# A change to a kernel

A Trainium2 kernel in raw Bass. Each change is traced through the code before it is run; then its result is given, and at the end why.

## The inputs

The reference program's inputs, by name, type and shape:

~~~text
x: float32 [16, 64, 128, 128]
L0_conv_bias: float32 [1, 64, 1, 1]
L0_conv_up_filter: float32 [12, 12]
L0_conv_dn_filter: float32 [12, 12]
L1_conv_ln1_w: float32 [1, 64, 1, 1]
L1_conv_ln1_b: float32 [1, 64, 1, 1]
L1_conv_pw1_w: float32 [128, 64]
L1_conv_pw1_b: float32 [128]
L1_conv_dw_w: float32 [128, 1, 3, 3]
L1_conv_dw_b: float32 [128]
L1_conv_sca_w: float32 [64, 64]
L1_conv_sca_b: float32 [64]
L1_conv_pw2_w: float32 [64, 64]
L1_conv_pw2_b: float32 [64]
L1_conv_ln2_w: float32 [1, 64, 1, 1]
L1_conv_ln2_b: float32 [1, 64, 1, 1]
L1_conv_pw3_w: float32 [128, 64]
L1_conv_pw3_b: float32 [128]
L1_conv_pw4_w: float32 [64, 64]
L1_conv_pw4_b: float32 [64]
L1_conv_beta1: float32 [1, 64, 1, 1]
L1_conv_beta2: float32 [1, 64, 1, 1]
~~~

## The kernel

This version passes the check below. Parts that the changes do not touch are left out, as marked.

~~~python
from contextlib import ExitStack
import concourse.bass as bass
from concourse import mybir
F32 = mybir.dt.float32
F32R = mybir.dt.float32r
BF16 = mybir.dt.bfloat16
I32 = mybir.dt.int32
ALU = mybir.AluOpType
ACT = mybir.ActivationFunctionType
AX = mybir.AxisListType
P = 128
UP = 2 * P
# ... lines 13 to 16 left out
SLOPE = 0.2
# ... lines 18 to 20 left out
def build(nc, x, bias, up_filter, dn_filter, ln1_w, ln1_b, pw1_w, pw1_b, dw_w, dw_b, sca_w, sca_b,
          pw2_w, pw2_b, ln2_w, ln2_b, pw3_w, pw3_b, pw4_w, pw4_b, beta1, beta2, out):
    B, C, H, W = x.shape
    assert (C, H, W) == (64, P, P) and tuple(up_filter.shape) == (TAPS, TAPS)
    IMGS = B * C
    STEPS = IMGS // 2
    HW = H * W
    HALF = HW // 2
    CHUNK_ROWS = 16
    CHUNKS = H // CHUNK_ROWS
    BLOCK_ROWS = 4
# ... lines 32 to 37 stand in the diff
    l0_half = l0_out.rearrange("n (s r) w -> s n (r w)", s=2)
    out_half = out.rearrange("b c (s r) w -> s (b c) (r w)", s=2)
    with ExitStack() as ctx:
        def sb(name, shape, dt=F32):
            return ctx.enter_context(nc.sbuf_tensor(name, shape, dt))
        def sem(name):
            return ctx.enter_context(nc.semaphore(name))
        bank = [ctx.enter_context(nc.psum_tensor(f"bank{i}", [P, 512], F32)) for i in range(8)]
# ... lines 46 to 63 left out
        BAND = 2 * UP
        tap_of = sb("tap_of", [P, BAND], I32)
        res = sb("res", [P, HALF])
        gate = sb("gate", [P, HALF])
        split = sb("split", [P, 2, CHUNK_ROWS + 2, W + 2], F32R)
        paired = sb("paired", [P, 2, CHUNK_ROWS + 2, W + 2], F32R)
        masked = gate[:, 0:PAIRS * BAND].rearrange("p (t o) -> p t o", t=PAIRS)
        t_out = sb("t_out", [P, 2, 2, N])
        part = sb("part", [P, 4, 2, N], F32R)
        tapped = gate[:, PAIRS * BAND:PAIRS * BAND + 9 * P].rearrange("p (t o) -> p t o", t=9)
# ... lines 74 to 81 stand in the diff
            for d in dims.values():
                n *= d
            at = used.get(id(home), 0)
            used[id(home)] = at + n
# ... lines 86 to 100 stand in the diff
        band2 = gate[:, 0:PAIRS * 2 * UP].rearrange("p (s o) -> p s o", s=PAIRS)
        used.clear()
        PADW = W + 6
        raw2 = work(res_home, "p (s m w) -> p s m w", s=2, m=4, w=W)
        x_pad = work(res_home, "p (s m w) -> p s m w", s=2, m=4, w=PADW)
        z_pad = work(res_home, "p (s q r m w) -> p s q r m w", s=2, q=2, r=2, m=4, w=PADW)
        y2 = work(res_home, "p (s m w) -> p s m w", s=2, m=4, w=W)
        rawc = sb("rawc", [P, 2, CHUNK_ROWS + 2, W])
        masked2 = rawc[:, :, :, :].rearrange("p s r w -> p (s r w)")[:, 0:PAIRS * UP].rearrange(
            "p (t o) -> p t o", t=PAIRS)
        bias_bc = rawc[:, :, :, :].rearrange("p s r w -> p (s r w)")[:, PAIRS * UP:PAIRS * UP + IMGS].rearrange(
            "p (b c) -> p b c", b=B)
        w_hi = sb("w_hi", [P, 9, P], F32R)
# ... lines 114 to 117 left out
        t_gate2 = sb("t_gate2", [P, 2, N])
# ... lines 119 to 156 left out
        vector_landed = sem("vector_landed")
        tap_index = sem("tap_index")
        dve_prep = sem("dve_prep")
        pool_prep = sem("pool_prep")
        taps_ready = sem("taps_ready")
        corr_ready = sem("corr_ready")
# ... lines 163 to 180 stand in the diff
        y_stored = [sem(f"y_stored{i}") for i in range(2)]
        rank_known = sem("rank_known")
        g_bands = sem("g_bands")
        g_chain = sem("g_chain")
        g_landed = [sem(f"g_landed{i}") for i in range(2)]
        g_zeroed = sem("g_zeroed")
# ... lines 187 to 193 left out
        pe_prep = sem("pe_prep")
# ... lines 195 to 236 left out
        tgate2_ready = sem("tgate2_ready")
        gate2_ready = sem("gate2_ready")
        pw4_done = sem("pw4_done")
        sum_ready = sem("sum_ready")
        outb_ready = sem("outb_ready")
        out_stored = [sem(f"out_stored{i}") for i in range(2)]
# ... lines 243 to 248 stand in the diff
            for g in range(8):
                step(g, g // 2, g % 4, live(g))
            with eng.Fori(2, STEPS // 4) as i:
                for k in range(4):
                    step(i * 4 + k, i * 2 + k // 2, k, [True] * lags)
            for g in range(STEPS, STEPS + lags - 1):
                step(g, g // 2, g % 4, live(g))
# ... lines 256 to 264 left out
        def by_rank(eng, separable, general):
            eng.wait_ge(rank_known, 1)
            flag = eng.value_load(is_rank1[0:1, 0:1], min_val=0, max_val=1)
            with eng.If(flag > 0):
                separable()
            with eng.Else():
                general()
# ... lines 272 to 288 left out
        PIECES = ((0, 6), (6, 12), (12, CHUNK_ROWS + 2))
        PIECE_AT = ((0,), (1,), (2,), ())
        def ln2_index(b):
            return 2 * b if not (isinstance(b, int) and b == B) else 2 * B - 1
        @block.sync
        def _(sp):
            for f, src in enumerate((up_filter, dn_filter)):
# ... lines 296 to 299 left out
            def load(u, slot, wait):
                if wait:
                    sp.wait_ge(x_biased, u - 1)
                sp.dma_start(raw[:, slot, :, :], x_rows[:, bass.ds(u * 4, 4), :]).then_inc(x_landed[slot], 16)
            def store(u, slot):
                sp.wait_ge(y_ready, u * 2 + 2)
                sp.dma_start(l0_rows[:, bass.ds(u * 4, 4), :], y[:, slot, :, :]).then_inc(y_stored[slot], 16)
            def load_chunk(b, c, slot, wait=True):
# ... lines 308 to 315 left out
                lo = 1 if c == 0 else 0
                n = CHUNK_ROWS + 2 - lo - (1 if c == CHUNKS - 1 else 0)
                row = 0 if c == 0 else c * CHUNK_ROWS - 1
                for s in range(2):
                    sp.dma_start(rawc[64 * s:64 * s + 64, slot, lo:lo + n, :],
# ... lines 321 to 330 left out
            def separable():
# ... lines 332 to 340 left out
                load_first(x_biased, True)
# ... lines 342 to 345 left out
            def general():
                def unit(u, slot, now, before):
                    if now:
                        if not (isinstance(u, int) and u < 2):
# ... lines 350 to 360 left out
            by_rank(sp, separable, general)
# ... lines 362 to 369 left out
            def load_res(b, q):
                if not (isinstance(b, int) and b == 0):
# ... lines 372 to 385 left out
            def batch(b, conv, tail, nxt):
                def stages(*parts):
                    for q in parts if nxt else ():
                        load_stage(b + 1, q)
                def stores(*parts):
                    for q in parts if tail else ():
                        store_out(b - 1, q)
                def residuals(*parts):
                    for q in parts if conv else ():
# ... lines 395 to 427 left out
        def _(pool):
            for lo, n, base, step, per_row in ((0, UP, PAD_LO + 1, -1, 2), (UP, P, PAD_LO, -2, 1),
                                               (UP + P, P, P + PAD_LO, -2, 1)):
                pool.iota(tap_of[:, lo:lo + n], [[step, n]], base=base,
                          channel_multiplier=per_row).then_inc(tap_index, 1)
            pool.iota(diag_of[:, :], [[-1, P]], base=0, channel_multiplier=1).then_inc(tap_index, 1)
            for n, at in enumerate(range(0, P, 32)):
                pool.wait_ge(tap_index, 4 + n)
                pool.iota(part_of[at:at + 32, :], [[0, P]], base=0, channel_multiplier=1).then_inc(tap_index, 1)
# ... lines 437 to 443 left out
            def prep(ins):
                made[0] += 1
                ins.then_inc(pool_prep, 1)
                pool.wait_ge(pool_prep, made[0])
# ... lines 448 to 461 left out
            for n, taps in enumerate(((0, 1, 2), (6, 7, 8), (0, 3, 6), (2, 5, 8), (0,), (2,), (6,), (8,))):
# ... lines 463 to 465 left out
            for at in (32, 64):
                prep(nc.gpsimd.tensor_copy(corr_o[:, at:at + 8], corr_o[:, 0:8]))
# ... lines 468 to 476 left out
            for dst, corners in ((edge_top, (4, 5)), (edge_bottom, (6, 7))):
                for at, n in zip((0, W - 1), corners):
                    prep(where(colsum[:, 0:1], n))
                    prep(nc.gpsimd.tensor_tensor(dst[:, at:at + 1], dst[:, at:at + 1], colsum[:, 0:1], ALU.add))
# ... lines 481 to 483 left out
            pool.wait_ge(filt_landed, 48)
            for b in range(1, B):
                pool.tensor_copy(bias_bc[:, b, :], bias_bc[:, 0, :]).then_inc(bias_spread, 1)
            if B > 1:
                pool.wait_ge(bias_spread, B - 1)
            bias_flat = bias_bc[:, :, :].rearrange("p b c -> p (b c)")
# ... lines 490 to 503 stand in the diff
                pool.wait_ge(g_zeroed, 2)
                def unit(u, slot, now, before):
                    pool.wait_ge(g_landed[slot], (u - slot) * 8 + 16)
                    if not (isinstance(u, int) and u < 2):
                        pool.wait_ge(g_up_done, u * 4 - 4)
                    pool.tensor_tensor(x_pad[:, slot, :, 3:3 + W], raw2[:, slot, :, :],
# ... lines 510 to 512 left out
            by_rank(pool, separable, general)
            pool.memset(split[:, :, :, 0:W + 2:W + 1].bitcast(F32), 0.0).then_inc(pads_zeroed, 1)
            pool.memset(paired[:, :, :, 0:W + 2:W + 1].bitcast(F32), 0.0).then_inc(pads_zeroed, 1)
            pool.wait_ge(pads_zeroed, 2)
            pool.memset(paired[C:P, :, CHUNK_ROWS + 1, :].bitcast(F32), 0.0).then_inc(pads_zeroed, 1)
            pool.wait_ge(pads_zeroed, 3)
            def split_lo(b, c, piece):
                slot, q = c % 2, b * CHUNKS + c
                lo, hi = PIECES[piece]
                if c == 0:
                    lo = max(lo, 1)
# ... lines 524 to 527 left out
                pool.tensor_tensor(split[C:P, slot, lo:hi, 1:W + 1], rawc[C:P, slot, lo:hi, :],
                                   split[C:P, slot, lo:hi, 1:W + 1], ALU.subtract).then_inc(split_done, 1)
                pool.wait_ge(split_done, q * len(PIECES) + piece + 1)
            def tail_lo(source, hi_ready, n, slot, done):
                pool.wait_ge(hi_ready, n + 1)
                pool.tensor_tensor(part[:, slot, 1, :], source, part[:, slot, 0, :],
                                   ALU.subtract).then_inc(done, 1)
# ... lines 535 to 548 left out
                    following = (b, i // BLOCKS + 1) if i < SPLIT_AT else (b + 1, 0)
                    if conv and i < SPLIT_AT or nxt and i >= SPLIT_AT:
                        for piece in PIECE_AT[i % BLOCKS]:
                            split_lo(*following, piece)
                    if tail and conv and 0 <= j - 1 < TAIL:
                        tail_lo(gate2[:, (j - 1) % 2, :], gate2_hi_ready, (b - 1) * TAIL + j - 1,
                                2 + (j - 1) % 2, gate2_parts)
# ... lines 556 to 611 stand in the diff
                                 start=True, stop=True).then_inc(pe_prep, 1)
            pe.wait_ge(corr_ready, 1)
            nc.tensor.matmul(bank[7][:, P:2 * P], corr_o[:, :], ident[:, :], start=True, stop=True)
            nc.tensor.matmul(bank[7][:, 2 * P:3 * P], w_nat[:, 1, :, :].rearrange("p a c -> p (a c)"),
                             ident[:, :], start=True, stop=True)
            for n, dst in ((2, bank[7][:, 3 * P:3 * P + C]), (3, bank[7][:, 3 * P + C:4 * P]), (4, bank[4][:, 0:C])):
                mm = nc.tensor.matmul(dst, w_nat[0:C, n, :, :].rearrange("p a c -> p (a c)"),
                                      ident[0:C, 0:C], start=True, stop=True)
# ... lines 620 to 626 stand in the diff
                def unit(u, slot, now, before):
                    if now:
                        pe.wait_ge(g_biased, u + 1)
                        for q in range(2):
                            for h in range(2):
                                acc = bank[2 * q + h]
                                if not (isinstance(u, int) and u < 1):
                                    pe.wait_ge(g_z_ready, u * 4 - 3 + 2 * q + h)
                                taps = range(q, PAIRS, 2)
                                for t in taps:
                                    at = 3 + (t + q - 6) // 2
                                    mm = nc.tensor.matmul(acc[:, :], band2[:, t, h * P:(h + 1) * P],
                                                          x_pad[:, slot, :, at:at + W],
                                                          start=(t == q), stop=(t == taps[-1]))
                                mm.then_inc(g_up_done, 1)
                    if before:
                        pe.wait_ge(g_z_ready, u * 4)
                        if not (isinstance(u, int) and u < 2):
                            pe.wait_ge(g_y_ready, u - 1)
                        n = 0
                        for t in range(PAIRS):
                            q = (t + 1) % 2
                            at = 3 + (t - 5 - q) // 2
                            for h in range(2):
                                mm = nc.tensor.matmul(bank[4][:, :], band2[:, t, UP + h * P:UP + (h + 1) * P],
                                                      z_pad[:, 1 - slot, q, h, :, at:at + W],
                                                      start=(n == 0), stop=(n == 2 * PAIRS - 1))
                                n += 1
                        mm.then_inc(g_down_done, 1)
                each_unit(pe, unit, True)
            by_rank(pe, separable, general)
            def conv_block(b, i):
# ... lines 659 to 666 left out
                if not (isinstance(b, int) and b == 0 and i < 3):
                    pe.wait_ge(gate_done, n - (1, 1, 4)[i] if i < 3 else n - 2)
                acc = bank[i % 3]
                def window(tile, t):
                    lo = BLOCK_ROWS * j + t // 3
                    return tile[:, slot, lo:lo + BLOCK_ROWS, t % 3:t % 3 + W]
                for t in range(3):
                    nc.tensor.matmul(acc[:, :], w_lo_pair[:, t, :], window(paired, t), start=(t == 0),
                                     stop=False, skip_group_check=True)
                nc.tensor.matmul(acc[:, :], w_lo_col[:, :], col_pair[:, slot, BLOCK_ROWS * j:BLOCK_ROWS * (j + 1), :],
                                 start=False, stop=False, skip_group_check=True)
                nc.tensor.matmul(acc[:, :], w_lo_last[:, :], window(paired, 8), start=False,
                                 stop=False, skip_group_check=True)
                nc.tensor.matmul(acc[:, :].rearrange("p (r w) -> p r w", w=W)[:, :, 0:W:W - 1],
                                 corr_part[:, :], edge_cols[:, :, :], start=False, stop=False,
                                 skip_group_check=True)
                if i == 0:
                    nc.tensor.matmul(acc[:, 0:W], corr_part[:, :], edge_top[:, :], start=False,
                                     stop=False, skip_group_check=True)
                if i == SLOTS - 1:
                    nc.tensor.matmul(acc[:, N - W:N], corr_part[:, :], edge_bottom[:, :],
                                     start=False, stop=False, skip_group_check=True)
                for t in range(9):
                    mm = nc.tensor.matmul(acc[:, :], w_hi[:, t, :], window(split, t), start=False,
                                          stop=(t == 8), skip_group_check=True)
                mm.then_inc(conv_done, 1)
# ... lines 693 to 699 left out
            def three_terms(acc, w, data):
                nc.tensor.matmul(acc[:, :], w[:, 1, :], data[:, 0, :], start=True, stop=False)
                nc.tensor.matmul(acc[:, :], w[:, 0, :], data[:, 0, :], start=False, stop=False)
                return nc.tensor.matmul(acc[:, :], w[:, 0, :], data[:, 1, :], start=False, stop=True)
            def pw2_block(b, j):
                if j >= 2:
                    pe.wait_ge(x2_ready, b * TAIL + j - 1)
                elif not (isinstance(b, int) and b == 0):
                    pe.wait_ge(sum_ready, b * TAIL - 1 + j)
                pe.wait_ge(gate_parts, b * TAIL + j + 1)
                three_terms(bank[3 + j % 2], w2_part, part[:, j % 4, :, :]).then_inc(pw2_done, 1)
            def ffn_block(b, j):
                n = b * TAIL + j
                if j >= 2:
# ... lines 714 to 716 left out
                    three_terms(bank[3 + j % 2], w4_part, part[:, 2 + j % 2, :, :]).then_inc(pw4_done, 1)
                if j < TAIL:
                    pe.wait_ge(x2_parts, n + 1)
                    if not (isinstance(b, int) and b == 0 and j < 1):
                        pe.wait_ge(tgate2_ready, n)
                    three_terms(bank[5], w3_part[:, :, 1, :], part[:, j % 2, :, :]).then_inc(u2_done, 1)
                    if not (isinstance(b, int) and b == 0 and j < 1):
                        pe.wait_ge(gate2_ready, n)
                    three_terms(bank[6], w3_part[:, :, 0, :], part[:, j % 2, :, :]).then_inc(u1_done, 1)
            def batch(b, conv, tail, nxt):
                for i in range(SLOTS):
                    if tail and i == LN2_AT + 2:
                        swap_stats(ln2_index(b))
                    if tail and i == FFN_AT:
                        pe.wait_ge(ln2_ready, b)
                        for o in range(2):
                            mm = nc.tensor.matmul(bank[7][:, 8 + o:9 + o], wbd3[:, o, :], ln2ab[:, 1:2],
                                                  start=True, stop=True)
                        mm.then_inc(b3_done, 1)
# ... lines 736 to 754 left out
        def _(act):
# ... lines 756 to 758 left out
            for n, (src, rows) in enumerate(((pw1_w, P), (pw3_w, P), (pw2_w, C), (pw4_w, C), (sca_w, C))):
                for s in range(2):
                    act.dma_start(w_nat[0:rows, n, s, :], src[:, :]).then_inc(const_landed, 16)
            def col_load(n, src, lo=0):
                for s in range(2):
                    act.dma_start(col[64 * s:64 * s + 64, n:n + 1], src[lo:lo + C, :]).then_inc(vector_landed, 16)
# ... lines 765 to 767 left out
            col_load(SCAB, sca_b.rearrange("(c a) -> c a", a=1))
            col_load(PW2B, pw2_b.rearrange("(c a) -> c a", a=1))
            col_load(LN2W, ln2_w.rearrange(vec4))
            col_load(LN2B, ln2_b.rearrange(vec4))
            col_load(PW3B1, pw3_b.rearrange("(c a) -> c a", a=1))
            col_load(PW3B2, pw3_b.rearrange("(c a) -> c a", a=1), C)
# ... lines 774 to 808 stand in the diff
                    for n in range(4):
                        q, h = n // 2, n % 2
                        act.wait_ge(g_up_done, u * 4 + n + 1)
                        if n == 0 and not (isinstance(u, int) and u < 2):
                            act.wait_ge(g_down_done, u - 1)
                        nc.scalar.activation(z_pad[:, slot, q, h, :, 3:3 + W],
# ... lines 815 to 821 stand in the diff
                lo, hi = (1 if c == 0 else 0), CHUNK_ROWS + (1 if c == CHUNKS - 1 else 2)
                act.wait_ge(chunk_landed[slot], b * (16 * CHUNKS) + (c - slot) * 16 + 32)
                flat = rawc[:, slot, lo:hi, :].rearrange("p r w -> p (r w)")
                nc.scalar.activation(flat, flat, ACT.Identity, bias=ln1ab[:, 1:2],
                                     scale=ln1ab[:, 0:1]).then_inc(chunk_normed, 1)
            def pair_chunk(b, c):
                slot, q = c % 2, b * CHUNKS + c
                lo, hi = (1 if c == 0 else 0), CHUNK_ROWS + (1 if c == CHUNKS - 1 else 2)
                act.wait_ge(chunk_normed, q + 1)
                if not (isinstance(b, int) and b == 0 and c < 2):
                    act.wait_ge(conv_done, (q - 1) * BLOCKS)
                nc.scalar.activation(paired[0:C, slot, lo:hi, 1:W + 1], rawc[0:C, slot, lo:hi, :],
                                     ACT.Copy).then_inc(pair_top, 1)
            def col_chunk(b, c):
                slot = c % 2
                rows = CHUNK_ROWS - (1 if c == CHUNKS - 1 else 0)
                nc.scalar.activation(col_pair[0:C, slot, 0:rows, 1:W], rawc[0:C, slot, 2:2 + rows, 0:W - 1],
                                     ACT.Copy).then_inc(col_lower, 1)
            def gate_block(b, i):
                n = b * SLOTS + i
                act.wait_ge(conv_done, n + 1)
                if not (isinstance(b, int) and b == 0 and i < 2):
# ... lines 844 to 849 left out
            def gate_hi(b, j):
                if j >= 4:
                    act.wait_ge(pw2_done, b * TAIL + j - 3)
                nc.scalar.activation(part[:, j % 4, 0, :], gate[:, j * N:(j + 1) * N],
                                     ACT.Copy).then_inc(gate_hi_ready, 1)
            def x2_hi(b, j):
# ... lines 856 to 858 left out
                nc.scalar.activation(part[:, j % 2, 0, :], res[:, j * N:(j + 1) * N],
                                     ACT.Copy).then_inc(x2_hi_ready, 1)
            def ffn_block(b, j):
                n = b * TAIL + j
                if 1 <= j <= TAIL:
# ... lines 864 to 866 left out
                    nc.scalar.activation(part[:, 2 + (j - 1) % 2, 0, :], gate2[:, (j - 1) % 2, :],
                                         ACT.Copy).then_inc(gate2_hi_ready, 1)
                if j < TAIL:
                    act.wait_ge(u2_done, n + 1)
                    if not (isinstance(b, int) and b == 0 and j < 2):
                        act.wait_ge(gate2_ready, n - 1)
                    nc.scalar.activation(t_gate2[:, j % 2, :], bank[5][:, :], ACT.Identity,
# ... lines 874 to 929 left out
        def _(dve):
            made = [0]
            def prep(ins):
                made[0] += 1
                ins.then_inc(dve_prep, 1)
                dve.wait_ge(dve_prep, made[0])
# ... lines 936 to 949 left out
            prep(nc.vector.tensor_tensor(resid[:, :, :, :], ratio[:, :, :, :], resid[:, :, :, :], ALU.subtract))
# ... lines 951 to 963 left out
            dve.wait_ge(tap_index, 13)
            for a in range(2):
                for lo, hi, f in ((0, UP, 0), (UP, BAND, 1)):
                    for t in range(PAIRS):
                        ins = nc.vector.tensor_scalar(masked[:, t, lo:hi], tap_of[:, lo:hi], float(t),
                                                      pairs[:, 2 * f + a, t:t + 1], ALU.is_equal, ALU.mult)
# ... lines 970 to 977 stand in the diff
                own = slice(64 * s, 64 * s + 64)
                prep(nc.vector.tensor_scalar(wsca[:, own], bank[4][:, 0:C], 1.0 / HW, None, ALU.mult))
            before_paths = made[0]
# ... lines 981 to 994 stand in the diff
                    for first in (32, 64):
                        for at in range(first, 96, 32):
                            lanes = slice(at, at + 32)
                            prep(nc.vector.tensor_tensor(corr[lanes, :], corr[lanes, :], corr_part[lanes, :],
                                                         ALU.subtract))
                            prep(nc.vector.tensor_copy(corr_part[lanes, :], corr[lanes, :]))
                if n == 5:
                    for s in range(2):
                        lanes, own = slice(64 * s, 64 * s + 64), slice(64 * s, 64 * s + 64)
                        for o in range(2):
                            prep(nc.vector.tensor_copy(wbd3[lanes, o, own],
                                                       bank[7][lanes, 2 * P + C * o:2 * P + C * o + C]))
                        prep(nc.vector.tensor_copy(wbd2[lanes, own], bank[7][lanes, 3 * P:3 * P + C]))
                        prep(nc.vector.tensor_copy(wbd4[lanes, own], bank[7][lanes, 3 * P + C:4 * P]))
                    prep(nc.vector.tensor_copy(w4_part[:, 0, :], wbd4[:, :]))
                    prep(nc.vector.tensor_tensor(w4_part[:, 1, :], wbd4[:, :], w4_part[:, 0, :], ALU.subtract))
                    dve.wait_ge(vector_landed, 16 * 22)
                    prep(nc.vector.tensor_tensor(colsum[:, 1:2], col[:, PW2B:PW2B + 1], col[:, BETA1:BETA1 + 1],
                                                 ALU.mult))
                    prep(nc.vector.scalar_tensor_tensor(out=col[:, OUTB:OUTB + 1], in0=col[:, PW4B:PW4B + 1],
                                                        scalar=col[:, BETA2:BETA2 + 1], in1=colsum[:, 1:2],
# ... lines 1016 to 1047 stand in the diff
                    made2[0] += 1
                    ins.then_inc(g_chain, 1)
                    dve.wait_ge(g_chain, made2[0])
                link(nc.vector.memset(filt_pad[:, :, :, :], 0.0))
                for f in range(2):
                    link(nc.vector.tensor_copy(filt_pad[:, f, 1:TAPS + 1, 1:TAPS + 1], filt[:, f, :, :]))
                    link(nc.vector.tensor_tensor(pairs1[:, f, :, :], filt_pad[:, f, 0:PAIRS, :],
# ... lines 1055 to 1058 left out
                for f in range(2):
                    for s in range(PAIRS):
                        for t in range(PAIRS):
                            ins = nc.vector.tensor_scalar(masked2[:, t, :], tap_of[:, f * UP:(f + 1) * UP],
# ... lines 1063 to 1065 left out
                        link(nc.vector.tensor_reduce(band2[:, s, f * UP:(f + 1) * UP],
                                                     masked2[:, :, :].rearrange("p t o -> p o t"), AX.X, ALU.add))
                dve.sem_inc(g_bands, 1)
                def unit(u, slot, now, before):
# ... lines 1070 to 1076 left out
                    if before:
                        dve.wait_ge(g_down_done, u)
                        if not (isinstance(u, int) and u < 3):
# ... lines 1080 to 1084 left out
                if j == 0:
                    dve.wait_ge(first_landed, 32)
                nc.vector.bn_stats(stats1[:, j, :], gate[:, j * N:(j + 1) * N]).then_inc(bn1_done, 1)
            def separable():
                def step_and_stats(g, u, k, live):
                    step(g, u, k, live)
# ... lines 1091 to 1099 stand in the diff
                    weights_out(n)
                general()
                for j in range(TAIL):
                    bn_first(j)
            by_rank(dve, separable, general_and_stats)
            CHAIN = 9
# ... lines 1106 to 1108 left out
            def norm_coefs(n, w, b_, ab, ready):
# ... lines 1110 to 1117 left out
                link(nc.vector.tensor_tensor(lnt[:, 2:3], mv[:, 0:1], bank[7][:, 0:1], ALU.subtract))
# ... lines 1119 to 1134 left out
            def split_chunk(b, c):
                slot, q = c % 2, b * CHUNKS + c
                lo, hi = (1 if c == 0 else 0), CHUNK_ROWS + (1 if c == CHUNKS - 1 else 2)
                if not (isinstance(b, int) and b == 0 and c < 2):
                    dve.wait_ge(conv_done, (q - 1) * BLOCKS)
                if c == 0:
                    nc.vector.memset(split[:, slot, 0, :].bitcast(F32), 0.0)
                    nc.vector.memset(paired[0:C, slot, 0, :].bitcast(F32), 0.0)
                if c == CHUNKS - 1:
                    nc.vector.memset(split[:, slot, CHUNK_ROWS + 1, :].bitcast(F32), 0.0)
                    nc.vector.memset(paired[0:C, slot, CHUNK_ROWS + 1, :].bitcast(F32), 0.0)
                    nc.vector.memset(paired[C:P, slot, CHUNK_ROWS, :].bitcast(F32), 0.0)
                    nc.vector.memset(col_pair[:, slot, CHUNK_ROWS - 1, :].bitcast(F32), 0.0)
                dve.wait_ge(chunk_normed, q + 1)
                nc.vector.tensor_copy(split[:, slot, lo:hi, 1:W + 1], rawc[:, slot, lo:hi, :]).then_inc(split_hi, 1)
            def pair_chunk(b, c):
                slot, q = c % 2, b * CHUNKS + c
                hi = CHUNK_ROWS + (1 if c == CHUNKS - 1 else 2)
                nc.vector.tensor_copy(paired[C:P, slot, 0:hi - 1, 1:W + 1],
                                      rawc[C:P, slot, 1:hi, :]).then_inc(pair_bottom, 1)
                rows = CHUNK_ROWS - (1 if c == CHUNKS - 1 else 0)
                nc.vector.tensor_copy(col_pair[C:P, slot, 0:rows, :],
                                      rawc[C:P, slot, 2:2 + rows, :]).then_inc(col_upper, 1)
            def gate_block(b, i, tail):
                n = b * SLOTS + i
                half, at = i // TAIL, i % TAIL
                dve.wait_ge(tgate_ready, n + 1)
                if tail and half == 0:
                    dve.wait_ge(gate_parts, (b - 1) * TAIL + at + 1)
                lanes = slice(64 * half, 64 * half + 64)
                nc.vector.scalar_tensor_tensor(
                    out=gate[lanes, at * N:(at + 1) * N], in0=bank[i % 3][0:C, :], scalar=col_o[0:C, 2:3],
                    in1=t_gate[:, i % 2, :], op0=ALU.add, op1=ALU.mult,
                    accum_out=gsum[lanes, at:at + 1]).then_inc(gate_done, 1)
# ... lines 1169 to 1181 left out
            def gate_ffn(b, j):
# ... lines 1183 to 1185 left out
                if not (isinstance(b, int) and b == 0 and j < 2):
                    dve.wait_ge(gate2_parts, n - 1)
                nc.vector.scalar_tensor_tensor(out=gate2[:, j % 2, :], in0=bank[6][:, :],
                                               scalar=bias3[:, 0:1], in1=t_gate2[:, j % 2, :],
                                               op0=ALU.add, op1=ALU.mult).then_inc(gate2_ready, 1)
            def gate_ffn_lo(b, j):
                dve.wait_ge(gate2_hi_ready, b * TAIL + j + 1)
                nc.vector.tensor_tensor(part[:, 2 + j % 2, 1, :], gate2[:, j % 2, :],
                                        part[:, 2 + j % 2, 0, :], ALU.subtract).then_inc(gate2_parts, 1)
            def add_ffn(b, o):
                slot = o // 2 % 2
                dve.wait_ge(pw4_done, b * TAIL + o + 1)
                if o % 2 == 0 and not (isinstance(b, int) and b == 0 and o < 4):
# ... lines 1199 to 1209 left out
            def batch(b, conv, tail, nxt):
                for i in range(SLOTS):
# ... lines 1212 to 1219 left out
                    if tail and i == 0:
# ... lines 1221 to 1226 left out
                        nc.vector.tensor_tensor(w2_part[:, 1, :], wbd2_b[:, :], w2_part[:, 0, :],
                                                ALU.subtract).then_inc(w2_ready, 1)
# ... lines 1229 to 1239 left out
                    if tail and i == LN2_AT + 2:
# ... lines 1241 to 1248 left out
                        nc.vector.tensor_tensor(w3_part[:, 1, :, :], wbd3_b[:, :, :], w3_part[:, 0, :, :],
                                                ALU.subtract).then_inc(w3_ready, 1)
# ... lines 1251 to 1282 left out
~~~

## The check

Each version is built for the chip and then run in the instruction-level simulator with its race detector on. The run must end, and the outputs must be finite and agree with the reference within bounds. A version can fail by a data race, a semaphore race, a deadlock, NaN or inf, wrong values, a read of memory that it has not written, or a refusal by the build. The simulator fills memory that was never written with NaN and refuses most reads of bytes that still belong to an earlier tile.

## Change 1, to the kernel above

~~~diff
--- before.py
+++ after.py
@@ -32,6 +32,11 @@
     BLOCKS = CHUNK_ROWS // BLOCK_ROWS
     N = BLOCK_ROWS * W
     TAIL = HALF // N
+    TILE = P // 2
+    UP_N = W + 6
+    UP_AT = (0, UP - UP_N)
+    DOWN_N = W // 2 + 4
+    DOWN_AT = (0, W - DOWN_N)
     l0_out = nc.dram_tensor("l0_out", [IMGS, H, W], F32, kind="Internal").ap()
     x_rows = x.rearrange("b c h w -> h (b c) w")
     l0_rows = l0_out.rearrange("n h w -> h n w")
@@ -74,8 +79,6 @@
         col_pair = sb("col_pair", [P, 2, CHUNK_ROWS, W], F32R)
         band = t_out[:, :, :, :].rearrange("p a b n -> p (a b n)")[:, 0:2 * BAND].rearrange(
             "p (a o) -> p a o", a=2)
-        band_hi, band_lo = (part[:, s, :, :].rearrange("p h n -> p (h n)").rearrange("p (a o) -> p a o", a=2)
-                            for s in range(2))
         used = {}
         def work(home, pattern, **dims):
             n = 1
@@ -86,15 +89,12 @@
             assert at + n <= home.shape[-1]
             return home[:, at:at + n].rearrange(pattern, **dims)
         res_home = res[:, :]
-        split_home = split[:, :, :, :].rearrange("p s r w -> p (s r w)")
-        paired_home = paired[:, :, :, :].rearrange("p s r w -> p (s r w)")
         raw = work(res_home, "p (s m w) -> p s m w", s=2, m=4, w=W)
         biased = work(res_home, "p (s m w) -> p s m w", s=2, m=4, w=W)
         z = work(res_home, "p (s c m u) -> p s c m u", s=2, c=2, m=2, u=UP)
         y = work(res_home, "p (s m w) -> p s m w", s=2, m=4, w=W)
-        x_hi, x_lo = (work(split_home, "p (s m w) -> p s m w", s=2, m=4, w=W) for _ in range(2))
-        s1_hi, s1_lo = (work(split_home, "p (s m u) -> p s m u", s=2, m=2, u=UP) for _ in range(2))
-        s3_hi, s3_lo = (work(paired_home, "p (s r n) -> p s r n", s=2, r=2, n=2 * W) for _ in range(2))
+        s1 = work(res_home, "p (s m u) -> p s m u", s=2, m=2, u=UP)
+        s3 = work(res_home, "p (s k m h) -> p s k m h", s=2, k=2, m=2, h=H)
         filt_pad = sb("filt_pad", [P, 2, TAPS + 2, TAPS + 2])
         pairs2 = sb("pairs2", [P, 2, PAIRS, PAIRS])
         pairs1 = sb("pairs1", [P, 2, PAIRS, TAPS + 2])
@@ -163,18 +163,17 @@
         consts_ready = sem("consts_ready")
         bias_spread = sem("bias_spread")
         bands_ready = sem("bands_ready")
+        taps_staged = sem("taps_staged")
         x_landed = [sem(f"x_landed{i}") for i in range(2)]
         x_biased = sem("x_biased")
-        x_hi_ready = sem("x_hi_ready")
-        x_split = sem("x_split")
         s1_done = sem("s1_done")
-        s1_hi_ready = sem("s1_hi_ready")
         s1_out = sem("s1_out")
+        s1_top = sem("s1_top")
+        s2_top = sem("s2_top")
         s2_done = sem("s2_done")
         z_scaled = sem("z_scaled")
         z_ready = sem("z_ready")
         s3_done = sem("s3_done")
-        s3_hi_ready = sem("s3_hi_ready")
         s3_out = sem("s3_out")
         s4_done = sem("s4_done")
         y_ready = sem("y_ready")
@@ -243,6 +242,8 @@
         block = ctx.enter_context(nc.Block())
         def tap_bank(t):
             return bank[5 + t // 4][:, t % 4 * P:t % 4 * P + P]
+        def tap_staged(t):
+            return t_gate2[:, t // 4, t % 4 * P:t % 4 * P + P] if t < 8 else tap_bank(t)
         def each_step(eng, step, lags):
             def live(g):
                 return [0 <= g - lag < STEPS for lag in range(lags)]
@@ -490,14 +491,12 @@
             def separable():
                 def unit(u, slot, now, before):
                     pool.wait_ge(x_landed[slot], (u - slot) * 8 + 16)
+                    if not (isinstance(u, int) and u < 2):
+                        pool.wait_ge(s1_done, u * 2 - 2)
                     pool.tensor_tensor(biased[:, slot, :, :], raw[:, slot, :, :],
                                        bias_flat[:, bass.ds(u * 4, 4)].unsqueeze(2).to_broadcast([P, 4, W]),
                                        ALU.add).then_inc(x_biased, 1)
-                    pool.wait_ge(x_hi_ready, u + 1)
-                    pool.tensor_tensor(x_lo[:, slot, :, :], biased[:, slot, :, :], x_hi[:, slot, :, :],
-                                       ALU.subtract).then_inc(x_split, 1)
                 each_unit(pool, unit, False)
-                pool.wait_ge(s4_done, STEPS)
             def general():
                 pool.memset(x_pad[:, :, :, :], 0.0).then_inc(g_zeroed, 1)
                 pool.memset(z_pad[:, :, :, :, :, :], 0.0).then_inc(g_zeroed, 1)
@@ -556,56 +555,82 @@
             each_batch(pool, batch)
         @block.tensor
         def _(pe):
-            def parts(t, a, lo, n):
-                return t[:, a, lo:lo + n]
+            def z_bank(par, c):
+                return bank[(1, 5)[par] + c]
+            def up_rows(half, kk, m):
+                slot, pos = kk // 2, 2 * (kk % 2) + m
+                rows, at = slice(TILE * half, TILE * half + TILE), UP_AT[half]
+                return nc.tensor.matmul(bank[0][:, m * UP + at:m * UP + at + UP_N], biased[rows, slot, pos, :],
+                                        band[rows, 0, at:at + UP_N], start=(m == 0 and half == 0),
+                                        stop=(half == 1), skip_group_check=True)
+            def up_cols(half, par, c, m):
+                rows, at = slice(TILE * half, TILE * half + TILE), UP_AT[half]
+                return nc.tensor.matmul(z_bank(par, c)[:, m * UP + at:m * UP + at + UP_N],
+                                        s1[rows, par, m, c * P:(c + 1) * P], band[rows, 1, at:at + UP_N],
+                                        start=(m == 0 and half == 0), stop=(half == 1), skip_group_check=True)
+            def down(acc, data, a, k, start, stop):
+                at = DOWN_AT[k]
+                for cols in range(0, P, TILE):
+                    mm = nc.tensor.matmul(acc[cols:cols + TILE, at:at + DOWN_N], data[:, cols:cols + TILE],
+                                          band[:, a, UP + k * P + at:UP + k * P + at + DOWN_N],
+                                          start=start, stop=stop, skip_group_check=True)
+                return mm
             def step(g, u, k, live):
+                top, bottom = (k - 1) % 2, k % 2
+                if live[0]:
+                    if k % 2 == 0:
+                        pe.wait_ge(x_biased, u + 1)
+                    if not (isinstance(g, int) and g < 1):
+                        pe.wait_ge(s1_out, g)
+                    up_rows(0, k, 0)
                 if live[2]:
-                    h, kk = g - 2, (k - 2) % 4
-                    slot, pos = kk // 2, 2 * (kk % 2)
-                    if kk % 2 == 0:
-                        pe.wait_ge(x_split, u)
+                    pe.wait_ge(s2_top, g - 1)
+                    up_cols(1, bottom, 0, 0)
+                if live[0]:
+                    up_rows(0, k, 1).then_inc(s1_top, 1)
+                if live[2]:
+                    up_cols(1, bottom, 0, 1).then_inc(s2_done, 1)
+                if live[1]:
+                    pe.wait_ge(s1_out, g)
+                    if not (isinstance(g, int) and g < 3):
+                        pe.wait_ge(z_ready, g * 2 - 4)
+                    up_cols(0, top, 0, 0)
+                if live[2]:
+                    up_cols(1, bottom, 1, 0)
+                if live[1]:
+                    up_cols(0, top, 0, 1)
+                if live[2]:
+                    up_cols(1, bottom, 1, 1).then_inc(s2_done, 1)
+                if live[1]:
+                    up_cols(0, top, 1, 0)
+                if live[0]:
+                    pe.wait_ge(s1_top, g + 1)
+                    up_rows(1, k, 0)
+                if live[1]:
+                    up_cols(0, top, 1, 1).then_inc(s2_top, 1)
+                if live[0]:
+                    up_rows(1, k, 1).then_inc(s1_done, 1)
+                if live[4]:
+                    h, par = g - 4, k % 2
+                    pe.wait_ge(s3_out, h + 1)
                     if not (isinstance(h, int) and h < 1):
-                        pe.wait_ge(s1_out, h)
+                        pe.wait_ge(y_ready, h)
                     for m in range(2):
-                        for n, (xp, wp) in enumerate(((x_hi, band_lo), (x_hi, band_hi), (x_lo, band_hi))):
-                            mm = nc.tensor.matmul(bank[0][:, m * UP:(m + 1) * UP], xp[:, slot, pos + m, :],
-                                                  parts(wp, 0, 0, UP), start=(m == 0 and n == 0),
-                                                  stop=(n == 2), skip_group_check=True)
-                    mm.then_inc(s1_done, 1)
+                        for r in range(2):
+                            mm = down(bank[4][:, m * W:(m + 1) * W], s3[:, par, r, m, :], 1, r,
+                                      m == 0 and r == 0, r == 1)
+                    mm.then_inc(s4_done, 1)
                 if live[3]:
                     h, par = g - 3, (k - 3) % 2
-                    pe.wait_ge(s1_out, h + 1)
-                    for c in range(2):
-                        if not (isinstance(h, int) and h < 1):
-                            pe.wait_ge(z_ready, h * 2 - 1 + c)
-                        for n, (wp, dp) in enumerate(((band_lo, s1_hi), (band_hi, s1_hi), (band_hi, s1_lo))):
-                            mm = nc.tensor.matmul(bank[1 + c][:, :], parts(wp, 1, c * P, P),
-                                                  dp[:, par, :, :].rearrange("p m u -> p (m u)"),
-                                                  start=(n == 0), stop=(n == 2))
-                        mm.then_inc(s2_done, 1)
-                if live[4]:
-                    h, par = g - 4, k % 2
                     pe.wait_ge(z_ready, h * 2 + 2)
                     if not (isinstance(h, int) and h < 1):
                         pe.wait_ge(s3_out, h)
-                    acc = bank[3][:, :].rearrange("p (r m w) -> p r m w", r=2, m=2)
                     for n in range(8):
                         r, m, c = n // 4, n // 2 % 2, n % 2
-                        mm = nc.tensor.matmul(acc[:, r, m, :], z[:, par, c, m, r * P:(r + 1) * P],
-                                              parts(band, 1, UP + c * P, P),
-                                              start=(n == 0), stop=(c == 1), skip_group_check=True)
+                        at = (r * 2 + m) * H
+                        mm = down(bank[3][:, at:at + H], z[:, par, c, m, r * P:(r + 1) * P], 0, c,
+                                  n == 0, c == 1)
                     mm.then_inc(s3_done, 1)
-                if live[5]:
-                    h, par = g - 5, (k - 5) % 2
-                    pe.wait_ge(s3_out, h + 1)
-                    if not (isinstance(h, int) and h < 1):
-                        pe.wait_ge(y_ready, h)
-                    for r in range(2):
-                        for n, (wp, dp) in enumerate(((band_lo, s3_hi), (band_hi, s3_hi), (band_hi, s3_lo))):
-                            mm = nc.tensor.matmul(bank[4][:, 0:2 * W], parts(wp, 0, UP + r * P, P),
-                                                  dp[:, par, r, :], start=(r == 0 and n == 0),
-                                                  stop=(r == 1 and n == 2))
-                    mm.then_inc(s4_done, 1)
             pe.wait_ge(taps_ready, 1)
             for t in range(9):
                 nc.tensor.matmul(tap_bank(t), tapped[:, t, :], ident[:, :],
@@ -620,7 +645,8 @@
             mm.then_inc(pe_prep, 1)
             def separable():
                 pe.wait_ge(bands_ready, 1)
-                each_step(pe, step, 6)
+                pe.wait_ge(taps_staged, 2)
+                each_step(pe, step, 5)
             def general():
                 pe.wait_ge(g_bands, 1)
                 pe.wait_ge(g_zeroed, 2)
@@ -774,35 +800,26 @@
             col_load(PW4B, pw4_b.rearrange("(c a) -> c a", a=1))
             col_load(BETA1, beta1.rearrange(vec4))
             col_load(BETA2, beta2.rearrange(vec4))
+            act.wait_ge(pe_prep, 9)
+            for n in range(2):
+                nc.scalar.activation(t_gate2[:, n, :], bank[5 + n][:, :], ACT.Copy).then_inc(taps_staged, 1)
             def step(g, u, k, live):
-                if live[0] and k % 2 == 0:
-                    act.wait_ge(x_biased, u + 1)
-                    if not (isinstance(u, int) and u < 2):
-                        act.wait_ge(s1_done, u * 2 - 2)
-                    nc.scalar.activation(x_hi[:, k // 2, :, :], biased[:, k // 2, :, :],
-                                         ACT.Copy).then_inc(x_hi_ready, 1)
+                def scale_up(c):
+                    h, par = g - 2, k % 2
+                    act.wait_ge(s2_done, h * 2 + 1 + c)
+                    if c == 0 and not (isinstance(h, int) and h < 2):
+                        act.wait_ge(s3_done, h - 1)
+                    nc.scalar.activation(z[:, par, c, :, :].rearrange("p m u -> p (m u)"),
+                                         bank[(1, 5)[par] + c][:, :], ACT.Copy, scale=SLOPE).then_inc(z_scaled, 1)
                 if live[2]:
-                    h, par = g - 2, k % 2
-                    act.wait_ge(s1_done, h + 1)
-                    if not (isinstance(h, int) and h < 2):
-                        act.wait_ge(s2_done, h * 2 - 2)
-                    nc.scalar.activation(s1_hi[:, par, :, :].rearrange("p m u -> p (m u)"), bank[0][:, :],
-                                         ACT.Copy).then_inc(s1_hi_ready, 1)
-                if live[3]:
-                    h, par = g - 3, (k - 3) % 2
                     for c in range(2):
-                        act.wait_ge(s2_done, h * 2 + 1 + c)
-                        if c == 0 and not (isinstance(h, int) and h < 2):
-                            act.wait_ge(s3_done, h - 1)
-                        nc.scalar.activation(z[:, par, c, :, :].rearrange("p m u -> p (m u)"),
-                                             bank[1 + c][:, :], ACT.Copy, scale=SLOPE).then_inc(z_scaled, 1)
-                if live[4]:
-                    h, par = g - 4, k % 2
-                    act.wait_ge(s3_done, h + 1)
-                    if not (isinstance(h, int) and h < 2):
-                        act.wait_ge(s4_done, h - 1)
-                    nc.scalar.activation(s3_hi[:, par, :, :].rearrange("p r n -> p (r n)"), bank[3][:, :],
-                                         ACT.Copy).then_inc(s3_hi_ready, 1)
+                        scale_up(c)
+                if live[0]:
+                    act.wait_ge(s1_done, g + 1)
+                    if not (isinstance(g, int) and g < 2):
+                        act.wait_ge(s2_done, g * 2 - 2)
+                    nc.scalar.activation(s1[:, k % 2, :, :].rearrange("p m u -> p (m u)"), bank[0][:, :],
+                                         ACT.Copy).then_inc(s1_out, 1)
             def general():
                 act.wait_ge(g_zeroed, 2)
                 def unit(u, slot, now, before):
@@ -815,7 +832,7 @@
                                              bank[n][:, :].rearrange("p (m w) -> p m w", w=W),
                                              ACT.Copy, scale=SLOPE).then_inc(g_scaled, 1)
                 each_unit(act, unit, False)
-            by_rank(act, lambda: each_step(act, step, 6), general)
+            by_rank(act, lambda: each_step(act, step, 5), general)
             act.wait_ge(consts_ready, 1)
             def norm_chunk(b, c):
                 slot = c % 2
@@ -970,8 +987,6 @@
                     prep(ins)
                 prep(nc.vector.tensor_reduce(band[:, a, :], masked[:, :, :].rearrange("p t o -> p o t"),
                                              AX.X, ALU.add))
-            prep(nc.vector.tensor_copy(band_hi[:, :, :], band[:, :, :]))
-            prep(nc.vector.tensor_tensor(band_lo[:, :, :], band[:, :, :], band_hi[:, :, :], ALU.subtract))
             dve.sem_inc(bands_ready, 1)
             dve.wait_ge(pe_prep, 10)
             for s in range(2):
@@ -981,14 +996,15 @@
             OUT_PARTS = 6
             def weights_out(n):
                 if n == 0:
+                    dve.wait_ge(taps_staged, 2)
                     prep(nc.vector.memset(w_lo_last[:, :].bitcast(F32), 0.0))
                 for t in (2 * n, 2 * n + 1):
                     if t < 9:
-                        prep(nc.vector.tensor_copy(w_hi[:, t, :], tap_bank(t)))
+                        prep(nc.vector.tensor_copy(w_hi[:, t, :], tap_staged(t)))
                         lanes = slice(C, P) if t in (3, 4, 5, 7) else slice(0, C)
                         low = (w_lo_pair[lanes, t % 3, :] if t < 6 else w_lo_col[lanes, :] if t < 8
                                else w_lo_last[lanes, :])
-                        prep(nc.vector.tensor_tensor(low, tap_bank(t)[lanes, :], w_hi[lanes, t, :], ALU.subtract))
+                        prep(nc.vector.tensor_tensor(low, tap_staged(t)[lanes, :], w_hi[lanes, t, :], ALU.subtract))
                 if n == 4:
                     prep(nc.vector.tensor_copy(corr[:, :], bank[7][:, P:2 * P]))
                     prep(nc.vector.tensor_copy(corr_part[:, :], corr[:, :]))
@@ -1016,32 +1032,29 @@
                                                         op0=ALU.mult, op1=ALU.add))
                     dve.sem_inc(consts_ready, 1)
             def step(g, u, k, live):
+                def leaky_up(c):
+                    h, par = g - 2, k % 2
+                    dve.wait_ge(z_scaled, h * 2 + 1 + c)
+                    zc = z[:, par, c, :, :].rearrange("p m u -> p (m u)")
+                    nc.vector.tensor_tensor(zc, zc, bank[(1, 5)[par] + c][:, :], ALU.max).then_inc(z_ready, 1)
                 if live[2]:
-                    h, par = g - 2, k % 2
-                    dve.wait_ge(s1_hi_ready, h + 1)
-                    nc.vector.tensor_tensor(s1_lo[:, par, :, :].rearrange("p m u -> p (m u)"), bank[0][:, :],
-                                            s1_hi[:, par, :, :].rearrange("p m u -> p (m u)"),
-                                            ALU.subtract).then_inc(s1_out, 1)
-                if live[3]:
-                    h, par = g - 3, (k - 3) % 2
                     for c in range(2):
-                        dve.wait_ge(z_scaled, h * 2 + 1 + c)
-                        zc = z[:, par, c, :, :].rearrange("p m u -> p (m u)")
-                        nc.vector.tensor_tensor(zc, zc, bank[1 + c][:, :], ALU.max).then_inc(z_ready, 1)
+                        leaky_up(c)
                 if live[4]:
-                    h, par = g - 4, k % 2
-                    dve.wait_ge(s3_hi_ready, h + 1)
-                    nc.vector.tensor_tensor(s3_lo[:, par, :, :].rearrange("p r n -> p (r n)"), bank[3][:, :],
-                                            s3_hi[:, par, :, :].rearrange("p r n -> p (r n)"),
-                                            ALU.subtract).then_inc(s3_out, 1)
-                if live[5]:
-                    h, kk = g - 5, (k - 5) % 4
+                    h, kk = g - 4, k % 4
                     slot, pos = kk // 2, 2 * (kk % 2)
                     dve.wait_ge(s4_done, h + 1)
                     if kk % 2 == 0 and not (isinstance(h, int) and h < 4):
                         dve.wait_ge(y_stored[slot], (h - kk) * 4)
                     nc.vector.tensor_copy(y[:, slot, pos:pos + 2, :].rearrange("p m w -> p (m w)"),
                                           bank[4][:, 0:2 * W]).then_inc(y_ready, 1)
+                if live[3]:
+                    h, par = g - 3, (k - 3) % 2
+                    dve.wait_ge(s3_done, h + 1)
+                    if not (isinstance(h, int) and h < 2):
+                        dve.wait_ge(s4_done, h - 1)
+                    nc.vector.tensor_copy(s3[:, par, :, :, :].rearrange("p k m h -> p (k m h)"),
+                                          bank[3][:, :]).then_inc(s3_out, 1)
             def general():
                 made2 = [0]
                 def link(ins):
@@ -1091,9 +1104,9 @@
                     if isinstance(g, int) and 2 <= g < 2 + OUT_PARTS:
                         weights_out(g - 2)
                     if isinstance(g, int) and g >= STEPS:
-                        for j in range(4 * (g - STEPS), min(4 * (g - STEPS) + 4, TAIL)):
+                        for j in range(6 * (g - STEPS), min(6 * (g - STEPS) + 6, TAIL)):
                             bn_first(j)
-                each_step(dve, step_and_stats, 6)
+                each_step(dve, step_and_stats, 5)
             def general_and_stats():
                 made[0] = before_paths
                 for n in range(OUT_PARTS):
~~~

### Trace

1. The hunks in order:
   - Constants: TILE=64, UP_N=134, UP_AT=(0,122), DOWN_N=68, DOWN_AT=(0,60).
   - band_hi/band_lo over `part` go. The overlays in split and paired go. `s1` and `s3` join `res`.
   - Semaphores: x_hi_ready, x_split, s1_hi_ready, s3_hi_ready out; taps_staged, s1_top, s2_top in.
   - `tap_staged` puts taps 0-7 in t_gate2.
   - Pool: loses the x_lo work and the final `wait_ge(s4_done, STEPS)`, gains an s1_done wait.
   - PE: new step over banks 0, 1/2, 5/6, 3, 4; five lags.
   - ACT: stages banks 5 and 6, then a new step.
   - DVE: band split gone, weights read staged taps, new step, bn_first six per tail step.

2. Space in `res`: raw 1024, biased 1024, z 2048, y 1024, s1 1024, s3 1024, total 7168 of HALF=8192. `used.clear()` precedes the general path's buffers, so they start again at 0. It fits.

3. Does a truncated band drop taps? The iota for UP gives tap = PAD_LO+1 - o + 2p. The general path reads at `3 + (t + q - 6) // 2`, so tap = 2p - o + 6 and PAD_LO is 5. Padding W+6 and that offset fit PAIRS=13. Rows 0-63 reach o at most 126+6=132, inside 0..133. Rows 64-127 start at 128-6=122, exactly UP_AT[1]. For DOWN, tap = 5 - 2o + r. r<128 gives o up to 66, inside 0..67; r>=128 gives o from 61, inside 60..127. No nonzero column is cut.

4. Layout. Stage 1 gives [w, uh] with band 0. Stage 2 takes `s1[rows, par, m, c*P...]` as stationary and gives [uh in c, uw] with band 1. Stage 3 contracts uh with band 0, k=c, giving [uw in r, h] at (r*2+m)*H. Stage 4 contracts uw with band 1, k=r, giving [h, w]. This swaps the middle order only, and vertical stays band 0.

5. Written bits. Bank 0: only m=0, half=0 starts and clears the bank. Columns 0:134 are written, then 256:390 with clear bits. Half 1 writes 122:256, adding on 122:134 and overwriting 134:256; likewise m=1. Stage 2 repeats this per bank. In `down`, both 64-partition pieces of the first call carry start, so quadrants 0-1 and then 2-3 are cleared. c=1 adds on 60:68 and overwrites 68:128. The (r,m) blocks use disjoint columns. Every column gets written.

6. Do different row tiles meet in one bank? The Trainium skill's PSUM page says two TensorE writes from different row tiles to one bank must be kept apart. In bank 0, `up_rows(0, k, 1).then_inc(s1_top, 1)` and `wait_ge(s1_top, g + 1)` separate the halves. The next step's half 0 waits for `s1_out, g`, which follows s1_done. For z banks, h's half 0 ends with s2_top=h+1 in step h+1. Step h+2 waits g-1=h+1 before half 1. Between them only banks of the other parity are touched by half 0. `down` uses different column tiles, disjoint partitions, which that page allows together. Closed.

7. PE, first trips:
   - g=0: s1_top=1, s1_done=1; ACT gives s1_out=1.
   - g=1: waits s1_out 1; half 0 of h=0 into banks 1, 2; s2_top=1.
   - g=2: s1_out 2, s2_top 1; s2_done 1 and 2; h=1's half 0 into banks 5, 6.
   - g=3: half 0 of h=2 into banks 1, 2 waits z_ready 2, from DVE step 2. Then s3 for h=0 waits z_ready 2.
   - g=4: s3_out 1 from DVE step 3, then s4_done=1; s3 for h=1 waits z_ready 4 and s3_out 1.

   ACT's s1 copy in step g needs s1_done g+1, which PE reaches after waiting z_ready 2g-4, from DVE step g-1. Apart from `y_stored` and the waits in `weights_out`, that DVE step needs only PE step g-1 or earlier and ACT scale_up of step g-1. No cycle.

8. Reuse, middle g=20: ACT overwrites s1[0] after s2_done 38, the second increment of h=18. z[0] for h=18 waits s3_done 17, so h=16 is read. s3 for h=17 waits s4_done 16, meaning h=15 is consumed. Bank 4 for h=16 waits y_ready 16, and bank 3 for h=17 waits s3_out 17. biased for u=10 waits s1_done 18, whose last increment is step 17, the end of unit 8. All exact.

9. End: tail steps run to STEPS+3, where lag 4 gives h=STEPS-1. bn_first covers 0-5, 6-11, 12-15: TAIL=16, complete. At g=STEPS DVE has already signalled y_ready STEPS-3, one more than before, so first_landed is not farther off.

10. Staging: `act.wait_ge(pe_prep, 9)` counts the nine tap transposes, and TensorE matmuls complete in program order. Taps 0-3 fill bank 5 and 4-7 fill bank 6; copying is fp32 to fp32. PE waits `taps_staged, 2` before stage 2 touches banks 5, 6, and DVE waits it at n==0. Tap 8 stays in bank 7, not written by the step. ACT's transfers are issued before this wait. Later ACT writes to t_gate2 follow `consts_ready`, given after DVE's last weights part. The other users of t_gate2's bytes among left-out lines are not visible.

11. Is the removed `s4_done, STEPS` wait missed? Pool's memsets of split and paired needed it only for the overlays, which are gone. Do unwritten bytes now surface there? split rows: c=0 row 0 memset, rows 1-17 copied; c=7 row 17 memset; edge columns by Pool. paired upper lanes: rows 0-16 copied, row 17 memset by Pool, row 16 at c=7 by DVE. Every window row up to 17 is written.

12. Does a residual load hit s1/s3 in `res`? Deciding SP lines are left out. The general path already occupies 7408 columns there and shares the later SP code, and y_ready=STEPS implies every s1 and s3 read finished. Banks 0-2 before the convolution: PE itself waits s1_out STEPS and z_ready 2*STEPS.

13. Operands: K=64 at partitions 0 and 64, M=64 outputs at 0 and 64, at most 134 columns in one bank; tensor_tensor takes one PSUM input. All legal by the Trainium skill's TensorE and PSUM pages.

14. The riskiest access is half 1 accumulating into bank 0 or a z bank from another row tile; the s1_top and s2_top waits close it. Nothing found fails, so the forecast is a pass, with some doubt from hidden lines.

Verdict before the run: it passes the check (chance of passing: 85 in 100).

### Result

The version passed the check. It also gave the right result on a Trainium2 chip.

## Why change 1 passed

A near version failed with a data race:

~~~text
PsumBankConflict: PSUM bank conflict (core 0): PE WRITE(bank5) and the earlier DVE READ(bank5) both use PSUM bank 5, partitions 0-31, and nothing orders them: the earlier instruction is DVE instruction #80 and engine PE is only synchronized with DVE instructions through #74.
Prior Instruction I-8860 : DVE TensorCopy wait:S[dve_prep]>=29 out=[dt.float32r@w_hi_set:[[1152, 128], [1, 128]]] in=[dt.float32@bank5_set:[[512, 128], [1, 128]]]  update:S[dve_prep]++1
[cut]
~~~

From that version to this one:

~~~diff
--- before.py
+++ after.py
@@ -1001,5 +1001,5 @@
                 for t in (2 * n, 2 * n + 1):
                     if t < 9:
-                        prep(nc.vector.tensor_copy(w_hi[:, t, :], tap_bank(t)))
+                        prep(nc.vector.tensor_copy(w_hi[:, t, :], tap_staged(t)))
                         lanes = slice(C, P) if t in (3, 4, 5, 7) else slice(0, C)
                         low = (w_lo_pair[lanes, t % 3, :] if t < 6 else w_lo_col[lanes, :] if t < 8
~~~

The easiest place to break is the new use of banks 5 and 6. `return bank[(1, 5)[par] + c]` makes PE write them for parity 1, first at g=2 with `top` = 1. There it has waited for `s1_out` 2 but not `z_ready`, a wait that starts at g=3. DVE runs `weights_out(0)` in its own step 2, after `step`, so no PE wait covers those reads.

The version holds because taps 0-7 leave the banks first. ACT waits `pe_prep` 9 and copies both banks into `t_gate2`. PE enters the steps only after `pe.wait_ge(taps_staged, 2)`, and DVE reads `tap_staged(t)`. Tap 8 stays in bank 7, which `step` never writes.

The near version keeps `tap_bank(t)` in the `w_hi` copy. Its message names that instruction: a DVE TensorCopy from bank 5 to `w_hi`, instruction #80, while PE is synchronized with DVE only through #74. The PE write is likely the g=3 `up_cols(1, bottom, 0, 0)`, but the printed part of the message gives no PE instruction. The deciding rule, from the Trainium skill's PSUM page and the message, is that two engines on one bank and quadrant must be ordered. The near version on a chip was not run.

The trace in hindsight. The forecast was right. Step 10 decided it: ACT copies banks 5 and 6 after `pe_prep` 9, both PE and DVE wait for `taps_staged` 2, and tap 8 stays in bank 7. It did not spell out that DVE's weight reads at g=2 would otherwise meet PE's first odd-parity writes, and step 14 ranked the row-tile accumulation as riskiest instead. Steps 10 and 12 rested partly on left-out lines, for other users of `t_gate2` and for the residual loads into `res`; the passing run shows no fault from either.

To carry over. When a change gives a PSUM bank a new writer, list every remaining reader of its old contents on other engines, and check that each has moved to a copy or is ordered before the first new write.
